# A change to a kernel

A Trainium2 kernel in Tile for eight cores. Each change is traced through the code before it is run; then its result is given, and at the end why.

## The inputs

From the reference program:

~~~python
kernel_name = 'mk_xattn_ffn_d1_seqx_r8_8928dd'
~~~

The reference program's inputs, by name, type and shape, before any split over the cores:

~~~text
x: bfloat16 [32, 128, 128]
ctx_2048: bfloat16 [32, 128, 256]
mask_BxS2_fk1: bfloat16 [32, 128]
L0_xattn_W_src: bfloat16 [256, 256]
L0_xattn_b_src: bfloat16 [256]
L0_xattn_W_tgt: bfloat16 [128, 128]
L0_xattn_b_tgt: bfloat16 [128]
L0_xattn_W_out: bfloat16 [128, 256]
L0_xattn_b_out: bfloat16 [128]
L0_ffn_gate_w: bfloat16 [8, 128]
L0_ffn_gate_b: bfloat16 [8]
L0_ffn_w0: bfloat16 [8, 256, 128]
L0_ffn_b0: bfloat16 [8, 256]
L0_ffn_w1: bfloat16 [8, 256, 128]
L0_ffn_b1: bfloat16 [8, 256]
L0_ffn_w2: bfloat16 [8, 128, 256]
L0_ffn_b2: bfloat16 [8, 128]
~~~

## The kernel

This version passes the check below.

~~~python
import contextlib
import concourse.bass as bass
import concourse.tile as tile
from concourse import mybir
from concourse.libnrt import (
    PhysicalAddress,
    get_dma_mask_from_physical,
    logical_to_physical_core_id,
)
from concourse.masks import make_identity
BF16 = mybir.dt.bfloat16
F16 = mybir.dt.float16
F32 = mybir.dt.float32
ACT = mybir.ActivationFunctionType
ALU = mybir.AluOpType
AX = mybir.AxisListType
CORES = ("core_a", "core_b", "hbm")
SHIFT = 3.0
LO, HI = 0.0625, 32768.0
NE = 8
WARM = 7
def input_shard_spec():
    return {
        "x": (CORES, None, None),
        "ctx_2048": (CORES, None, None),
        "mask_BxS2_fk1": (CORES, None),
        "L0_ffn_w0": (CORES, None, None),
        "L0_ffn_w1": (CORES, None, None),
        "L0_ffn_w2": (CORES, None, None),
        "L0_ffn_b0": (CORES, None),
        "L0_ffn_b1": (CORES, None),
    }
def kernel(tc, ins, outs):
    nc = tc.nc
    pe, dve, act, pool, sp = nc.tensor, nc.vector, nc.scalar, nc.gpsimd, nc.sync
    out = outs[0]
    x, ctxd, mask = ins["x"], ins["ctx_2048"], ins["mask_BxS2_fk1"]
    st = contextlib.ExitStack()
    with st:
        cst = st.enter_context(tc.sbuf_pool(name="cst", bufs=1))
        sb = st.enter_context(tc.sbuf_pool(name="sb", bufs=1))
        ps = st.enter_context(tc.psum_pool(name="ps", bufs=3))
        pss = st.enter_context(tc.psum_pool(name="pss", bufs=1))
        def psum(shape, dt=F32, name="pt"):
            return ps.tile(shape, dt, name=name, tag="pt")
        def bank(tag, shape, dt=F32):
            return pss.tile(shape, dt, name=tag, tag=tag)
        misc = bank("misc", [128, 512])
        wall = sb.tile([128, 8, 6, 128], F16, name="wall")
        every = sb.tile([128, 8, 2, 256], BF16, name="every")
        cc = st.enter_context(tc.collective(replica_groups=[list(range(8))], shared_outs=[wall[:], every[:]], sems=3))
        blk = contextlib.ExitStack()
        blk.enter_context(tc.block(schedule_with_timeline_sim=True))
        xs = sb.tile([128, 2, 2, 128], BF16, name="xs")
        ctx = sb.tile([128, 4, 256], BF16, name="ctx")
        wtgt = sb.tile([128, 128], BF16, name="wtgt")
        wsrc = sb.tile([128, 2, 256], BF16, name="wsrc")
        mskr = sb.tile([128, 512], BF16, name="mskr")
        mskb = mskr[:].rearrange("c (a o p j) -> c a o j p", a=2, o=1, j=2)
        bqp = sb.tile([128, 8, 32], BF16, name="bqp")
        w1n = sb.tile([128, 2, 128], BF16, name="w1n")
        w0n = sb.tile([128, 2, 128], BF16, name="w0n")
        w2n = sb.tile([128, 256], BF16, name="w2n")
        b1c = sb.tile([128, 2], BF16, name="b1c")
        b0c = sb.tile([128, 2], BF16, name="b0c")
        wout = sb.tile([128, 256], BF16, name="wout")
        bvc = sb.tile([128, 1], BF16, name="bvc")
        boutr = sb.tile([128, 128], BF16, name="boutr")
        gbb = sb.tile([128, 8], BF16, name="gbb")
        gws = sb.tile([8, 128], BF16, name="gws")
        b2s = sb.tile([8, 128], BF16, name="b2s")
        idf = cst.tile([128, 128], F32, name="idf")
        ones = cst.tile([128, 128], BF16, name="ones")
        ones2 = cst.tile([128, 512], BF16, name="ones2")
        shf = cst.tile([128, 1], F32, name="shf")
        eps = cst.tile([128, 1], F32, name="eps")
        mhalf = cst.tile([128, 4], F32, name="mhalf")
        sel = cst.tile([128, 2, 4, 32], BF16, name="sel")
        x2f = sb.tile([128, 2, 256], F16, name="x2f")
        scr = sb.tile([128, 2], F32, name="scr")
        sp.dma_start(out=xs[:].rearrange("p a j d -> p a (j d)"),
                     in_=x[:, :, :].rearrange("b t d -> (b t) d").rearrange("(a p j) d -> p a (j d)", a=2, j=2))
        sp.dma_start(out=wsrc[:], in_=ins["L0_xattn_W_src"][:, :].rearrange("(c o) i -> o c i", c=2))
        sp.dma_start(out=ctx[:], in_=ctxd[:, :, :].rearrange("b s i -> s b i"))
        make_identity(nc, idf[:])
        dve.memset(ones2[:], 1.0)
        dve.memset(ones[:], 1.0)
        dve.memset(shf[:], -SHIFT)
        dve.memset(eps[:], 1e-5)
        dve.memset(mhalf[:], -0.5)
        dve.memset(sel[:], 0.0)
        dve.memset(bqp[:], 0.0)
        dve.memset(boutr[:], 0.0)
        for i in range(WARM):
            pe.matmul(misc[:], lhsT=ones2[:, 0:128], rhs=ones2[:], start=True, stop=True)
        sp.dma_start(out=wtgt[:], in_=ins["L0_xattn_W_tgt"][:, :])
        mflat = mask[:, :].rearrange("b t -> (b t)")
        sp.dma_start(out=mskr[:], in_=mflat.rearrange("(o n) -> o n", o=1).to_broadcast([128, 512]))
        with nc.allow_non_contiguous_dma(reason="small vectors"):
            sp.dma_start(out=bqp[0:1, :, 0:16], in_=ins["L0_xattn_b_tgt"][:].rearrange("(o h i) -> o h i", o=1, h=8))
            sp.dma_start(out=w1n[:], in_=ins["L0_ffn_w1"][0, :, :].rearrange("(p c) d -> p c d", c=2))
            sp.dma_start(out=w0n[:], in_=ins["L0_ffn_w0"][0, :, :].rearrange("(p c) d -> p c d", c=2))
            sp.dma_start(out=w2n[:], in_=ins["L0_ffn_w2"][0, :, :])
            pool.dma_start(out=b1c[:], in_=ins["L0_ffn_b1"][0, :].rearrange("(p c) -> p c", c=2))
            pool.dma_start(out=b0c[:], in_=ins["L0_ffn_b0"][0, :].rearrange("(p c) -> p c", c=2))
            sp.dma_start(out=wout[:], in_=ins["L0_xattn_W_out"][:, :])
            pool.dma_start(out=bvc[:], in_=ins["L0_xattn_b_src"][128:256].rearrange("(o c) -> o c", c=1))
            sp.dma_start(out=boutr[0:1, :], in_=ins["L0_xattn_b_out"][:].rearrange("(o c) -> o c", o=1))
            sp.dma_start(out=gws[:], in_=ins["L0_ffn_gate_w"][:, :])
            sp.dma_start(out=gbb[:], in_=ins["L0_ffn_gate_b"][:].rearrange("(o c) -> o c", o=1).to_broadcast([128, 8]))
            sp.dma_start(out=b2s[:], in_=ins["L0_ffn_b2"][:, :])
        act.activation(scr[:, 0:1], shf[:], ACT.Exp)
        dve.tensor_copy(sel[:, :, :, 0:16], idf[:].rearrange("p (g h i) -> p g h i", g=2, h=4))
        idb = cst.tile([128, 128], BF16, name="idb")
        dve.tensor_copy(idb[:], idf[:])
        idh = cst.tile([128, 128], F16, name="idh")
        dve.tensor_copy(idh[:], idf[:])
        idh2 = cst.tile([128, 128], F16, name="idh2")
        dve.tensor_scalar(out=idh2[:], in0=idf[:], scalar1=0.5, scalar2=None, op0=ALU.mult)
        def selw(g):
            return sel[:, g].rearrange("p h i -> p (h i)")
        mvs, rs = {}, {}
        def stats1(src, pref, j):
            if j == 0:
                mvs[pref] = sb.tile([128, 2, 2], F32, name=pref + "mv")
                rs[pref] = sb.tile([128, 2, 6], F32, name=pref + "bs")
            dve.bn_stats(rs[pref][:, j, :], src[:, j, :])
        def stats2(pref, root=False):
            bs, mv = rs[pref], mvs[pref]
            for j in range(2):
                dve.bn_aggr(mv[:, j, :], bs[:, j, :])
            ve = sb.tile([128, 2], F32, name=pref + "ve")
            if root:
                act.activation(ve[:], mv[:, :, 1], ACT.Sqrt, bias=eps[:, 0:1])
                r = rs[pref] = sb.tile([128, 2], F32, name=pref + "r")
                dve.reciprocal(r[:], ve[:])
                return
            dve.tensor_scalar(out=ve[:], in0=mv[:, :, 1], scalar1=1e-5, scalar2=None, op0=ALU.add)
            r = rs[pref] = sb.tile([128, 2], F32, name=pref + "r")
            pool.tensor_tensor(out=r[:], in0=ve[:], in1=mhalf[:, 0:2], op=ALU.pow)
        def stats(src, pref, root=False):
            for j in range(2):
                stats1(src, pref, j)
            stats2(pref, root)
        def normalize(eng, src, dst, pref):
            for j in range(2):
                eng.tensor_scalar(out=dst[:, j, :], in0=src[:, j, :], scalar1=mvs[pref][:, j, 0:1], scalar2=rs[pref][:, j:j + 1], op0=ALU.subtract, op1=ALU.mult)
        xn = sb.tile([128, 2, 2, 128], F32, name="xn")
        xh = sb.tile([128, 2, 2, 128], F16, name="xh")
        xl = sb.tile([128, 2, 2, 128], F16, name="xl")
        qT = sb.tile([128, 2, 2, 2, 128], F16, name="qT")
        kT = sb.tile([128, 2, 2, 2, 128], F16, name="kT")
        ctxT = sb.tile([128, 2, 2, 256], BF16, name="ctxT")
        wqT = sb.tile([128, 2, 128], BF16, name="wqT")
        wkT = sb.tile([128, 2, 2, 128], BF16, name="wkT")
        et = sb.tile([128, 2, 4, 2, 2, 128], F16, name="et")
        pxts, pscs = {}, {}
        def ctx_half(a, eng):
            pct = psum([128, 2, 2, 128], BF16)
            for ic in range(2):
                for b in range(2):
                    pe.transpose(pct[:, ic, b, :], ctx[:, 2 * a + b, ic * 128:(ic + 1) * 128], idb[:])
            eng(ctxT[:, a], pct[:].rearrange("p c b s -> p c (b s)"))
        def xt_half(a, eng):
            pxt = pxts[a] = (psum([128, 256])[:] if a else misc[:, 0:256]).rearrange("p (j n) -> p j n", j=2)
            for j in range(2):
                pe.transpose(pxt[:, j, :], xn[:, a, j, :], idf[:])
            eng(xh[:, a], pxt)
        def xl_half(a):
            dve.tensor_tensor(out=xl[:, a], in0=pxts[a], in1=xh[:, a], op=ALU.subtract)
        def q_half(a):
            pq = psum([128, 2, 2, 128])
            for g in range(2):
                pe.matmul(pq[:, g], lhsT=wqT[:, g, :], rhs=xh[:, a], start=True, stop=False)
                pe.matmul(pq[:, g], lhsT=bqp[:, 4 * g:4 * g + 4, :].rearrange("o h i -> o (h i)"), rhs=ones2[:, 0:256], start=False, stop=True)
            dve.tensor_tensor(out=qT[:, a], in0=pq[:], in1=mskb[:, a].to_broadcast([128, 2, 2, 128]), op=ALU.mult)
        def k_half(a, eng):
            pk = psum([128, 2, 256])
            for g in range(2):
                for ic in range(2):
                    pe.matmul(pk[:, g, :], lhsT=wkT[:, ic, g, :], rhs=ctxT[:, a, ic, :], start=ic == 0, stop=ic == 1)
            eng(kT[:, a].rearrange("p g b s -> p g (b s)"), pk[:])
        def score_half(a):
            psc = pscs[a] = [bank(f"psc{h}", [128, 2, 2, 128]) for h in range(4)]
            for b in range(2):
                for g in range(2):
                    for h in range(4):
                        pe.matmul(psc[h][:, b, g, :].rearrange("p (j t) -> p j t", j=2),
                                  lhsT=kT[32 * h:32 * h + 32, a, g, b, :],
                                  rhs=qT[32 * h:32 * h + 32, a, g, :, 64 * b:64 * b + 64],
                                  start=True, stop=True, skip_group_check=True)
        def exp_half(a):
            for h in range(4):
                act.activation(et[:, a, h].rearrange("p b g t -> p (b g t)"), pscs[a][h][:].rearrange("p b g t -> p (b g t)"), ACT.Exp, bias=shf[:, 0:1], scale=0.25)
        w1p = sb.tile([128, 2, 128], F16, name="w1p")
        w0p = sb.tile([128, 2, 128], F16, name="w0p")
        mine = sb.tile([128, 6, 128], F16, name="mine")
        def expert_fold(wp, wn, bc):
            for c in range(2):
                pool.tensor_tensor(out=wp[:, c, :], in0=wn[:, c, :], in1=wn[:, c, 127:128].to_broadcast([128, 128]), op=ALU.subtract)
            pool.tensor_copy(wp[:, :, 127], bc[:])
        def turn_w2():
            pw2 = psum([128, 2, 128], BF16)
            for c in range(2):
                pe.transpose(pw2[:, c, :], w2n[:].rearrange("p (h c) -> p c h", c=2)[:, c, :], idb[:])
            dve.tensor_copy(mine[:, 4:6], pw2[:])
        def turn_w01():
            pw = psum([128, 4, 128], F16)
            for c in range(2):
                pe.transpose(pw[:, c, :], w1p[:, c, :], idh[:])
            for c in range(2):
                pe.transpose(pw[:, 2 + c, :], w0p[:, c, :], idh[:])
            dve.tensor_copy(mine[:, 0:4], pw[:])
        wvT = sb.tile([128, 2, 128], BF16, name="wvT")
        ind = sb.tile([128, 4], F32, name="ind")
        va = sb.tile([128, 4, 8, 17], F16, name="va")
        bvb = sb.tile([128, 128], BF16, name="bvb")
        woT = sb.tile([128, 2, 128], BF16, name="woT")
        gwT = sb.tile([128, 8], F32, name="gwT")
        woF = sb.tile([128, 128], F32, name="woF")
        cv = sb.tile([128, 128], F32, name="cv")
        xb = sb.tile([128, 2, 2, 128], F32, name="xb")
        pind = misc[:, 256:260]
        def keep_mask():
            for b in range(4):
                pe.matmul(pind[:, b:b + 1], lhsT=mskr[:, b * 128:(b + 1) * 128], rhs=idb[:, 0:1], start=True, stop=True, skip_group_check=True)
            dve.tensor_scalar(out=ind[:], in0=pind, scalar1=0.0, scalar2=None, op0=ALU.not_equal)
            pool.tensor_copy(va[:, :, :, 16], ind[:].rearrange("p (b h) -> p b h", h=1).to_broadcast([128, 4, 8]))
        def value_weights():
            pwt = psum([128, 2, 128], BF16)
            for ic in range(2):
                pe.transpose(pwt[:, ic, :], wsrc[:, 1, ic * 128:(ic + 1) * 128], idb[:])
            act.copy(wvT[:], pwt[:])
        def values():
            pv = psum([128, 4, 128])
            for b in range(4):
                for ic in range(2):
                    pe.matmul(pv[:, b, :], lhsT=ctxT[:, b // 2, ic, 128 * (b % 2):128 * (b % 2) + 128], rhs=wvT[:, ic, :], start=ic == 0, stop=ic == 1)
            dve.tensor_tensor(out=va[:, :, :, 0:16], in0=pv[:].rearrange("p b (h i) -> p b h i", h=8),
                              in1=ind[:].rearrange("p (b h i) -> p b h i", h=1, i=1).to_broadcast([128, 4, 8, 16]), op=ALU.mult)
        def out_weights():
            pwt2 = psum([128, 3, 128], BF16)
            for ic in range(2):
                pe.transpose(pwt2[:, ic, :], wout[:, ic * 128:(ic + 1) * 128], idb[:])
            pe.transpose(pwt2[:, 2, 0:8], gws[:], idb[0:8, 0:8])
            dve.tensor_copy(woT[:], pwt2[:, 0:2, :])
            dve.tensor_copy(gwT[:], pwt2[:, 2, 0:8])
            pool.tensor_copy(woF[:], woT[:, 1, :])
        def out_const():
            pcv = psum([128, 128])[:]
            pe.matmul(pcv, lhsT=bvb[:], rhs=woT[:, 1, :], start=True, stop=False, skip_group_check=True)
            pe.matmul(pcv, lhsT=ones[:], rhs=boutr[:], start=False, stop=True, skip_group_check=True)
            dve.tensor_copy(cv[:], pcv)
            for a in range(2):
                pool.tensor_tensor(out=xb[:, a], in0=xs[:, a], in1=cv[:].rearrange("p (j d) -> p j d", j=1).to_broadcast([128, 2, 128]), op=ALU.add)
        stats(xs[:, 0], "l10")
        normalize(dve, xs[:, 0], xn[:, 0], "l10")
        pwk = psum([128, 2, 2, 128])
        for ic in range(2):
            for g in range(2):
                pe.matmul(pwk[:, ic, g, :], lhsT=wsrc[:, 0, ic * 128:(ic + 1) * 128], rhs=selw(g), start=True, stop=True)
        act.copy(wkT[:], pwk[:])
        ctx_half(0, dve.tensor_copy)
        xt_half(0, act.copy)
        pwq = psum([128, 2, 128])
        for g in range(2):
            pe.matmul(pwq[:, g, :], lhsT=wtgt[:], rhs=selw(g), start=True, stop=True)
        act.copy(wqT[:], pwq[:])
        k_half(0, act.copy)
        q_half(0)
        stats(xs[:, 1], "l11")
        score_half(0)
        exp_half(0)
        value_weights()
        keep_mask()
        normalize(dve, xs[:, 1], xn[:, 1], "l11")
        ctx_half(1, dve.tensor_copy)
        xt_half(1, dve.tensor_copy)
        k_half(1, dve.tensor_copy)
        q_half(1)
        values()
        score_half(1)
        exp_half(1)
        pool.tensor_copy(bvb[:], bvc[:, 0:1].to_broadcast([128, 128]))
        expert_fold(w1p, w1n, b1c)
        expert_fold(w0p, w0n, b0c)
        pool.memset(x2f[:], 1.0)
        turn_w2()
        turn_w01()
        xl_half(0)
        xl_half(1)
        out_weights()
        out_const()
        blk.close()
        inc = cc.remote_dma_broadcast_einops(wall[:].rearrange("p r c d -> p r (c d)"), mine[:].rearrange("p c d -> p (c d)"), remote_sem=cc.sems[0], repeat="R p f -> S p R f")
        cc.wait_inc(cc.sems[0], inc, acquire=[wall[:]])
        blk.enter_context(tc.block(schedule_with_timeline_sim=True))
        act.activation(scr[:, 1:2], et[:, 1, 3, 1, 1, 127:128], ACT.Silu)
        rd = sb.tile([128, 2, 2, 8], F32, name="rd")
        u = sb.tile([128, 2, 2, 128], F32, name="u")
        uT = sb.tile([128, 2, 2, 128], F32, name="uT")
        x1 = sb.tile([128, 2, 2, 128], F32, name="x1")
        n2 = sb.tile([128, 2, 2, 128], F32, name="n2")
        x2T = sb.tile([128, 2, 2, 128], F32, name="x2T")
        gT = sb.tile([8, 2, 2, 128], F16, name="gT")
        gb = sb.tile([128, 2, 8, 256], F16, name="gb")
        xg = sb.tile([128, 2, 8, 256], F16, name="xg")
        lgs, tops, s12s, ges, ths, ggs = {}, {}, {}, {}, {}, {}
        dm = sb.tile([128, 2, 2, 8], F32, name="dm")
        okc = sb.tile([128, 32], BF16, name="okc")
        cnt = sb.tile([128, 1], F32, name="cnt")
        bad = sb.tile([128, 1], mybir.dt.int32, name="bad")
        def safe_check():
            dve.tensor_scalar(out=okc[:], in0=dm[:].rearrange("p a b h -> p (a b h)"), scalar1=HI, scalar2=None, op0=ALU.is_le)
            pf = psum([128, 32])
            pe.matmul(pf[:], lhsT=ones[:], rhs=okc[:], start=True, stop=True)
            dve.reduce_sum(cnt[:], pf[:], axis=AX.X)
            dve.tensor_scalar(out=bad[:], in0=cnt[:], scalar1=4096.0, scalar2=None, op0=ALU.not_equal)
        neg = sb.tile([128, 512], F32, name="neg")
        sm = sb.tile([128, 4, 128], F32, name="sm")
        qs = sb.tile([128, 128], F16, name="qs")
        rmx = sb.tile([128, 4], F32, name="rmx")
        ets = sb.tile([128, 4, 128], F16, name="ets")
        def true_max_half(a):
            for b in range(2):
                for g in range(2):
                    ngb = neg[:, 128 * (2 * a + b):128 * (2 * a + b) + 128].rearrange("p (h s) -> p h s", h=1)
                    dve.tensor_copy(qs[:].rearrange("c (j t) -> c j t", j=2), qT[:, a, g, :, 64 * b:64 * b + 64])
                    for h in range(4):
                        pr = bank(f"psc{h}", [128, 128])
                        pe.matmul(pr[:].rearrange("p (h s) -> p h s", h=1), lhsT=qs[32 * h:32 * h + 32, :], rhs=kT[32 * h:32 * h + 32, a, g, b, :], start=True, stop=True)
                        dve.tensor_tensor(out=sm[:, h:h + 1, :], in0=pr[:].rearrange("p (h s) -> p h s", h=1), in1=ngb, op=ALU.add)
                    dve.reduce_max(rmx[:], sm[:], axis=AX.X)
                    dve.tensor_scalar(out=rmx[:], in0=rmx[:], scalar1=-0.25, scalar2=None, op0=ALU.mult)
                    for h in range(4):
                        act.activation(ets[:, h, :], sm[:, h, :], ACT.Exp, bias=rmx[:, h:h + 1], scale=0.25)
                    prt = psum([128, 4, 128], F16)
                    for h in range(4):
                        pe.transpose(prt[:, h, :], ets[:, h, :], idh[:])
                    dve.tensor_copy(et[:, a, :, b, g, :], prt[:])
        def av_half(a, flag=True):
            pu = misc[:, 0:272].rearrange("p (b h i) -> p b h i", b=2, h=8)
            for b in range(2):
                for g in range(2):
                    for h in range(4):
                        pe.matmul(pu[:, b, g * 4 + h, :], lhsT=et[:, a, h, b, g, :], rhs=va[:, 2 * a + b, g * 4 + h, :], start=True, stop=True, skip_group_check=True)
            dve.reciprocal(rd[:, a], pu[:, :, :, 16])
            if flag:
                dve.scalar_tensor_tensor(out=dm[:, a], in0=rd[:, a], scalar=LO * HI, in1=pu[:, :, :, 16], op0=ALU.mult, op1=ALU.max)
            dve.tensor_tensor(out=u[:, a].rearrange("p b (h i) -> p (b h) i", h=8),
                              in0=pu[:, :, :, 0:16].rearrange("p b h i -> p (b h) i"),
                              in1=rd[:, a].rearrange("p b (h i) -> p (b h) i", i=1).to_broadcast([128, 16, 16]), op=ALU.mult)
        pos = {}
        def proj_half(a, eng):
            po = pos[a] = psum([128, 2, 128])
            for j in range(2):
                pe.matmul(po[:, j, :], lhsT=xh[:, a, j, :], rhs=woT[:, 0, :], start=j == 0, stop=False, skip_group_check=True)
                pe.matmul(po[:, j, :], lhsT=xl[:, a, j, :], rhs=woT[:, 0, :], start=False, stop=False, skip_group_check=True)
            put = psum([128, 2, 128])
            for b in range(2):
                pe.transpose(put[:, b, :], u[:, a, b, :], idf[:])
            eng(uT[:, a].rearrange("c j (b p) -> c b j p", b=2), put[:].rearrange("c b (j p) -> c b j p", j=2))
        def proj2_half(a):
            po = pos[a]
            for j in range(2):
                pe.matmul(po[:, j, :], lhsT=uT[:, a, j, :], rhs=woF[:], start=False, stop=True, skip_group_check=True)
            dve.tensor_tensor(out=x1[:, a], in0=po[:], in1=xb[:, a], op=ALU.add)
        def trans_half(a):
            pnt = psum([128, 2, 128])
            for j in range(2):
                pe.transpose(pnt[:, j, :], n2[:, a, j, :], idf[:])
            act.copy(x2T[:, a], pnt[:])
            dve.tensor_copy(x2f[0:127, a].rearrange("c (j p) -> c j p", j=2), x2T[0:127, a])
        def gate_logits(a):
            pl = psum([128, 2, 8])
            for j in range(2):
                pe.matmul(pl[:, j, :], lhsT=x2T[:, a, j, :], rhs=gwT[:], start=True, stop=True)
            lg = lgs[a] = sb.tile([128, 2, 8], F32, name=f"lg{a}")
            dve.tensor_tensor(out=lg[:], in0=pl[:], in1=gbb[:].rearrange("p (j e) -> p j e", j=1).to_broadcast([128, 2, 8]), op=ALU.add)
        def gate_top(a):
            lg = lgs[a]
            top = tops[a] = sb.tile([128, 2, 8], F32, name=f"top{a}")
            for j in range(2):
                dve.max(top[:, j, :], lg[:, j, :])
        def gate_sum(a):
            lg, top = lgs[a], tops[a]
            s12 = s12s[a] = sb.tile([128, 2, 1], F32, name=f"s12{a}")
            dve.tensor_tensor(out=s12[:], in0=top[:, :, 0:1], in1=top[:, :, 1:2], op=ALU.add)
            ge = ges[a] = sb.tile([128, 2, 8], F32, name=f"ge{a}")
            dve.tensor_tensor(out=ge[:], in0=lg[:], in1=top[:, :, 1:2].to_broadcast([128, 2, 8]), op=ALU.is_ge)
        def gate_tanh(a):
            lg = lgs[a]
            ce = sb.tile([128, 2, 8], F32, name=f"ce{a}")
            dve.scalar_tensor_tensor(out=ce[:], in0=s12s[a][:].to_broadcast([128, 2, 8]), scalar=-0.5, in1=lg[:], op0=ALU.mult, op1=ALU.add)
            th = ths[a] = sb.tile([128, 2, 8], F32, name=f"th{a}")
            act.activation(th[:], ce[:], ACT.Tanh)
        def gate2_half(a):
            gg = ggs[a] = sb.tile([128, 2, 8], F16, name=f"gg{a}")
            dve.scalar_tensor_tensor(out=gg[:], in0=ths[a][:], scalar=1.0, in1=ges[a][:], op0=ALU.add, op1=ALU.mult)
        def spread(a, ep, eng):
            gg = ggs[a]
            pg = bank(f"psc{2 + ep % 2}", [128, 2, 2, 128]) if a == 0 else psum([128, 2, 2, 128])
            for i in range(2):
                for j in range(2):
                    pe.matmul(pg[:, i, j, :], lhsT=gg[:, j, 2 * ep + i:2 * ep + i + 1].to_broadcast([128, 128]), rhs=idh2[:], start=True, stop=True)
            act.copy(gb[:, a, 2 * ep:2 * ep + 2].rearrange("p e (j n) -> p e j n", j=2), pg[:])
            eng.tensor_tensor(
                out=xg[:, a, 2 * ep:2 * ep + 2], in0=gb[:, a, 2 * ep:2 * ep + 2],
                in1=x2f[:, a].rearrange("c (e n) -> c e n", e=1).to_broadcast([128, 2, 256]), op=ALU.mult)
        def gtrans(a):
            pgt = psum([8, 2, 128], F16)
            for j in range(2):
                pe.transpose(pgt[:, j, :], ggs[a][:, j, :], idh[:])
            dve.tensor_scalar(out=gT[:, a], in0=pgt[:], scalar1=0.5, scalar2=None, op0=ALU.mult)
        y = sb.tile([128, 2, 2, 128], BF16, name="y")
        sl = sb.tile([128, 2, 8, 512], F16, name="sl")
        ag = sb.tile([128, 2, 8, 2, 256], F16, name="ag")
        paccs = {}
        def up(a, e):
            p1 = bank(f"psc{e % 2}", [128, 512])
            for c in range(2):
                pe.matmul(p1[:, c * 256:(c + 1) * 256], lhsT=wall[:, e, c, :], rhs=x2f[:, a], start=True, stop=True)
            act.activation(sl[:, a, e, :], p1[:], ACT.Silu)
        p0s = sb.tile([128, 8, 512], F16, name="p0s")
        def gated(a, e, tag=None, split=False):
            p0 = bank(tag or f"psc{2 + e % 2}", [128, 512])
            for c in range(2):
                pe.matmul(p0[:, c * 256:(c + 1) * 256], lhsT=wall[:, e, 2 + c, :], rhs=xg[:, a, e, :], start=True, stop=True)
            if split:
                act.copy(p0s[:, e, :], p0[:])
            dve.tensor_tensor(out=ag[:, a, e].rearrange("p c n -> p (c n)"), in0=p0s[:, e, :] if split else p0[:], in1=sl[:, a, e, :], op=ALU.mult)
        def down(a, e):
            if e == 0:
                paccs[a] = misc[:, 0:256].rearrange("p (j n) -> p j n", j=2)
            for c in range(2):
                for j in range(2):
                    pe.matmul(paccs[a][:, j, :], lhsT=ag[:, a, e, c, j * 128:(j + 1) * 128], rhs=wall[:, e, 4 + c, :], start=e == 0 and c == 0 and j == 0, stop=False, skip_group_check=True)
        def finish_half(a):
            for j in range(2):
                pe.matmul(paccs[a][:, j, :], lhsT=gT[:, a, j, :], rhs=b2s[:], start=False, stop=True, skip_group_check=True)
            dve.tensor_tensor(out=y[:, a], in0=paccs[a], in1=x1[:, a], op=ALU.add)
        av_half(0)
        proj_half(0, dve.tensor_copy)
        proj2_half(0)
        stats(x1[:, 0], "l20")
        normalize(dve, x1[:, 0], n2[:, 0], "l20")
        trans_half(0)
        gate_logits(0)
        gate_top(0)
        gate_sum(0)
        gate_tanh(0)
        gate2_half(0)
        av_half(1)
        proj_half(1, act.copy)
        proj2_half(1)
        safe_check()
        stats(x1[:, 1], "l21")
        normalize(dve, x1[:, 1], n2[:, 1], "l21")
        up(0, 0)
        up(0, 1)
        spread(0, 0, dve)
        spread(0, 1, dve)
        trans_half(1)
        gate_logits(1)
        gate_top(1)
        gate_sum(1)
        gate_tanh(1)
        gate2_half(1)
        up(0, 2)
        up(0, 3)
        gated(0, 0)
        gated(0, 1)
        up(0, 4)
        spread(0, 2, pool)
        down(0, 0)
        up(0, 5)
        spread(0, 3, pool)
        up(0, 6)
        up(0, 7)
        gtrans(0)
        for e in range(2, 8):
            gated(0, e)
            down(0, e - 1)
            up(1, e - 2)
            if e < 6:
                spread(1, e - 2, pool)
        gtrans(1)
        up(1, 6)
        gated(1, 0)
        down(0, 7)
        finish_half(0)
        up(1, 7)
        gated(1, 1, "psc3")
        for e in range(2, 8):
            gated(1, e, f"psc{(2, 3, 0, 1)[e % 4]}", split=e in (3, 5, 7))
            down(1, e - 2)
        down(1, 6)
        down(1, 7)
        finish_half(1)
        blk.close()
        flag = nc.values_load(bad[0:1, 0:1], min_val=0, max_val=1)
        with tc.If(flag != 0, preferred_fallthrough_block=False):
            dve.tensor_scalar(out=neg[:], in0=mskr[:], scalar1=0.0, scalar2=-1e30, op0=ALU.is_equal, op1=ALU.mult)
            for a in range(2):
                true_max_half(a)
                av_half(a, False)
                proj_half(a, dve.tensor_copy)
                proj2_half(a)
                stats(x1[:, a], f"l2{a}")
                normalize(dve, x1[:, a], n2[:, a], f"l2{a}")
                trans_half(a)
                gate_logits(a)
                gate_top(a)
                gate_sum(a)
                gate_tanh(a)
                gate2_half(a)
                gtrans(a)
                for e in range(8):
                    if e % 2 == 0:
                        spread(a, e // 2, dve)
                    up(a, e)
                    gated(a, e)
                    down(a, e)
                finish_half(a)
        orow = out[:, :, :].rearrange("b t d -> (b t) d").rearrange("(r a p j) d -> p r a (j d)", r=8, a=2, j=2)
        for arm in tc.SwitchCoreId([mybir.EngineType.Pool, mybir.EngineType.SP], n=256):
            rank = arm.logical % 8
            p0id = logical_to_physical_core_id(arm.logical - rank, arm.node_id_4, trn_type="TRN2")
            pa = PhysicalAddress.from_phys(p0id, node_id=arm.node_id_4)
            m = get_dma_mask_from_physical(int(arm) % 128, p0id)
            if rank:
                for a in range(2):
                    cc.remote_dma(every[:, rank, a, :], y[:, a].rearrange("p j d -> p (j d)"), remote_sem=cc.sems[1 + a], pid=pa.pnc, routing_id=pa.rid, dma_engine_mask=m)
            else:
                tot = 0
                for r in range(1, 8):
                    pr = logical_to_physical_core_id(arm.logical + r, arm.node_id_4, trn_type="TRN2")
                    tot += bin(get_dma_mask_from_physical(pr, p0id)).count("1")
                cc.wait_entry_barrier(synchronizes=[every[:]])
                for a in range(2):
                    cc.wait_inc(cc.sems[1 + a], tot, acquire=[every[:, :, a, :]])
                for a in range(2):
                    sp.dma_start(out=orow[:, 0, a, :], in_=y[:, a].rearrange("p j d -> p (j d)"))
                    sp.dma_start(out=orow[:, 1:8, a, :], in_=every[:, 1:8, a, :])
~~~

## The check

Each version is built for the chip and then run in the instruction-level simulator with its race detector on. The run must end, and the outputs must be finite and agree with the reference within bounds. A version can fail by a data race, a semaphore race, a deadlock, NaN or inf, wrong values, a read of memory that it has not written, or a refusal by the build. The simulator fills memory that was never written with NaN and refuses most reads of bytes that still belong to an earlier tile. Tile gives a tile its slot at its first write; tiles of one tag take their slots in the order in which the code first writes them, while other ready work may be reordered; a deadlock over slots is found when the kernel is built. The race detector takes semaphore waits and drains, with what follows from them, as order. Queue order serves between TensorE's matmuls and transposes, except in the row-tile case below; on another engine it does not order a compute instruction's write after an earlier compute instruction's read, whatever the distance. It also counts as data races, when nothing orders them, two engines on one PSUM bank and 32-partition quadrant, reads included; two matmuls from different row tiles of one tiling mode into one bank and quadrant; and two Pool instructions in which different Q7 cores both read or both write the same 16 partitions, the cores being counted from each operand's start partition. A wait on an engine's compute instruction covers its earlier compute instructions. Most reads of SBUF or PSUM bytes last written under another tensor's name are refused, padding included.

## Change 1, to the kernel above

~~~diff
--- before.py
+++ after.py
@@ -15,7 +15,7 @@
 ALU = mybir.AluOpType
 AX = mybir.AxisListType
 CORES = ("core_a", "core_b", "hbm")
-SHIFT = 3.0
+SHIFT = 40.0
 LO, HI = 0.0625, 32768.0
 NE = 8
 WARM = 7
~~~

### Trace

1. The diff has one hunk: `SHIFT = 3.0` becomes `SHIFT = 40.0`. Its one reader is `dve.memset(shf[:], -SHIFT)`, so the fp32 column `shf` [128, 1] holds -40 instead of -3. No buffer shape, PSUM bank, pool tag, semaphore or index changes.

2. Readers of `shf`. The first is `act.activation(scr[:, 0:1], shf[:], ACT.Exp)`. It gives exp(-40), about 4.2e-18, in the fp32 tile `scr`: finite, and never used as a value. The second is `exp_half`, with `bias=shf[:, 0:1], scale=0.25`, writing `et`, which is F16. By the Trainium skill's ScalarE page, ACTIVATE computes func(scale * in + bias), so each element becomes exp(0.25*s - 40).

3. Question: does F16 hold these values? The smallest F16 subnormal is 2^-24, about 6e-8, and half of it is about 3e-8, ln of which is about -17.3. A nonzero element therefore needs 0.25*s above roughly 22.7. With the old constant, 0.25*s - 3 had to stay below ln 65504 = 11.09, so 0.25*s stayed below about 14. At that bound the new exponent is -26, exp is about 5e-12, and it rounds to 0 in F16. First trip (a=0, h=0), middle (a=0, h=3) and last (a=1, h=3) behave alike: all of `et` becomes 0.

4. `av_half(0)` multiplies `et[:, a, h, b, g, :]` into `va`, whose column 16 holds the 0/1 key indicator. Each `pu[..., 16]` is a sum of zeros, hence 0. `va` itself stays finite, since its writers `values` and `keep_mask` do not use the shift.

5. Next is `dve.reciprocal(rd[:, a], pu[:, :, :, 16])`: 1/0 is inf, in all 16 columns of each partition. No clamp or epsilon lies between the PSUM sum and the reciprocal.

6. The guard follows: `dm` is max(rd * 2048, 0), with LO*HI = 0.0625*32768 = 2048, so it is inf. The next line forms `u` as 0 * inf = NaN. `proj_half(0)` transposes that NaN through the array, `proj2_half` adds it into `x1`, and `stats`, `n2`, `x2T` and the gate inputs become NaN, all before any branch.

7. Does the fallback run? `safe_check` tests `dm` against HI with is_le: inf gives 0. `okc` is all 0, `cnt` is 0, which differs from 4096 = 128*32, so `bad` is 1. `tc.If(flag != 0, ...)` is taken on every core.

8. Does the fallback restore finite data? `true_max_half` rebuilds scores from `qT` and `kT`, subtracts the row maximum and rewrites each `et[:, a, :, b, g, :]`. Its masked entries use -1e30, a finite number. For a row with a kept key the maximum term is exp(0) = 1, so the sum is at least 1. `av_half(a, False)`, projection, statistics, gates, `xg`, `sl`, `ag`, `gT` and `y` are all rewritten.

9. Could old NaN survive in PSUM? `down(a, 0)` starts with `start=e == 0 and c == 0 and j == 0`. By the Trainium skill's PSUM page that clears the bank's bits, so j=1 overwrites as well. `misc` and the `psc` banks are restarted likewise. Row 127 of `x2f` keeps its 1.0. The final `y` would be finite and plausibly right.

10. Ordering: the dependencies and engines are those of the unchanged lines. The fallback's four row tiles write four separate banks, `psc0` to `psc3`. The taken arm moves no read or write across a semaphore wait in the printed code.

11. The remaining question is whether non-finite values in the middle count. The check names NaN or inf as a failure of its own, and steps 5 and 6 produce both in ordinary SBUF tiles before the branch can replace them. The recovery in step 8 arrives later. The printed lines do not show how strictly intermediates are inspected, so a pass through the fallback keeps some weight.

12. Ranking: inf at `dve.reciprocal(rd[:, 0], ...)` in `av_half(0)` comes first and is certain on every schedule, followed at once by NaN in `u`. No race, slot or space fault was found. The forecast is a non-finite value on the way, with the `tc.If` arm as the one route to a pass.

Verdict before the run: it produces NaN or inf (chance of passing: 30 in 100).

### Result

The version produced NaN or inf.

~~~text
concourse.bass_interp.WorkerFailure: Worker process crashed during simulation: 1 (exit code 1), 2 (exit code 1), 3 (exit code 1), 4 (exit code 1), 5 (exit code 1), 6 (exit code 1), 7 (exit code 1), 8 (exit code 1)
Worker 1 raised bass_rust.NonfiniteError: rd_386 has 2048 nonfinite elements, 100%
(The other workers' errors are in this exception's `raised`, and on stderr.)
~~~

## Trying a fix

Steps 3 to 5 found it: `et` rounds to 0 in F16, so the reciprocal makes `rd_386` nonfinite, its 2048 elements being 128 partitions by 16 sums. The repair holds `et` and its matmul partner `va` in F32 and scales both guard bounds by exp(-37).

~~~diff
--- before.py
+++ after.py
@@ -17,5 +17,5 @@
 CORES = ("core_a", "core_b", "hbm")
 SHIFT = 40.0
-LO, HI = 0.0625, 32768.0
+LO, HI = 5.333e-18, 2.796e-12
 NE = 8
 WARM = 7
@@ -154,5 +154,5 @@
         wqT = sb.tile([128, 2, 128], BF16, name="wqT")
         wkT = sb.tile([128, 2, 2, 128], BF16, name="wkT")
-        et = sb.tile([128, 2, 4, 2, 2, 128], F16, name="et")
+        et = sb.tile([128, 2, 4, 2, 2, 128], F32, name="et")
         pxts, pscs = {}, {}
         def ctx_half(a, eng):
@@ -214,5 +214,5 @@
         wvT = sb.tile([128, 2, 128], BF16, name="wvT")
         ind = sb.tile([128, 4], F32, name="ind")
-        va = sb.tile([128, 4, 8, 17], F16, name="va")
+        va = sb.tile([128, 4, 8, 17], F32, name="va")
         bvb = sb.tile([128, 128], BF16, name="bvb")
         woT = sb.tile([128, 2, 128], BF16, name="woT")
~~~

Terms near exp(-40), about 4e-18, are normal F32 numbers, so sums and reciprocals stay finite and the shift cancels in `u`. LO*HI, about 1.5e-29, also fits F32, and the guard accepts the same unshifted sums as before. `et` grows by 8 KiB per partition and `va` by about 1 KiB, which should fit. Remaining risks are the new schedule and F32 matmuls 17 columns wide. Chance of passing: 87 in 100.

The patched version passed the check.

The run confirms that F32 `et` and `va` remove the inf at `rd` (not run on a chip); the guard bounds are used only after `rd` is written, so they have no part in that. The patch cures the fault and keeps `SHIFT = 40.0`; it gives up F16 storage of both tiles. The run does not test the new `LO, HI` apart from the dtypes. By the code, with the old bounds sums this small would fail the guard, and the `tc.If` arm would recompute the result from finite values (read, not run). A sum that is exactly zero, as with a batch whose keys are all masked, would still give inf in `av_half`.

## Why change 1 failed

The deciding rule is the message's: non-finite elements in a tile that later lines read, here `rd`, stop the run, before `safe_check` and `tc.If(flag != 0` are reached. In the passing kernel a shift of 3 protects the same lines: a zero score gives exp(-3), about 0.05, which F16 holds.

On a chip only the checker objects: the code makes `dm` inf, sets `bad`, and the `tc.If` arm rewrites `et` through `y` from finite scores (not run).

The trace in hindsight. Steps 3 to 5 decided it, and they hold. Recounted: half the smallest subnormal is about 3e-8, its logarithm about -17.3, the threshold 22.7; exp(-26) is about 5e-12. LO*HI is 2048 and 128*32 is 4096, as stated for the failing version.

Step 3's bound on the scores is an inference from the passing run, since the input values are not printed; the 100% in the message bears it out. The result settles step 11's doubt: the checker inspects intermediates and stops at `rd`. In the failing version steps 6 to 9, on the NaN in `u` and the recovery in the fallback, were not reached. The patched version supports the range reading: the same shift passes once `et` is F32.

To carry over. When a softmax shift changes, work out the range of exp(scale*s - shift) in the dtype that stores it and follow a zero sum into the reciprocal; under this checker, a fallback that later rewrites the result does not excuse the inf.
